# A change to a kernel

A Trainium2 kernel in raw Bass. Each change is traced through the code before it is run; then its result is given, and at the end why.

## The inputs

From the reference program:

~~~python
kernel_name = 'mk_xattn_ffn_d2_seqx_r8_5f6793'
~~~

The reference program's inputs, by name, type and shape:

~~~text
x: float32 [2, 256, 512]
ctx_4096: float32 [2, 512, 512]
mask_BxSxS2_ff0: float32 [2, 256, 512]
L0_xattn_x1_scale: float32 [1]
L0_xattn_x1_zp: float32 [1]
L0_xattn_x2_scale: float32 [1]
L0_xattn_x2_zp: float32 [1]
L0_ffn_w_gate: float32 [1376, 512]
L0_ffn_w_up: float32 [1376, 512]
L0_ffn_w_down: float32 [512, 1376]
L1_xattn_wq: float32 [512, 4096]
L1_xattn_wk: float32 [512, 1024]
L1_xattn_wv: float32 [512, 1024]
L1_xattn_wo: float32 [4096, 512]
L1_ffn_gate_w: float32 [1376, 512]
L1_ffn_up_w: float32 [1376, 512]
L1_ffn_down_w: float32 [512, 1376]
L1_ffn_gate_scale: float32 []
L1_ffn_up_scale: float32 []
L1_ffn_down_scale: float32 []
~~~

## The kernel

This version passes the check below. Parts that the changes do not touch are left out, as marked.

~~~python
from contextlib import ExitStack
import numpy as np
import concourse.bass as bass
from concourse import mybir
ALU = mybir.AluOpType
ACT = mybir.ActivationFunctionType
AX = mybir.AxisListType
F32 = mybir.dt.float32
F32R = mybir.dt.float32r
BF16 = mybir.dt.bfloat16
FP8 = mybir.dt.float8e4
U32 = mybir.dt.uint32
U16 = mybir.dt.uint16
I32 = mybir.dt.int32
P = 128
BATCH, SEQ, D, CTX = 2, 256, 512, 512
TOK = BATCH * SEQ
NT = TOK // P
KD = D // P
CTOK = BATCH * CTX
NCT = CTOK // P
NH, NKV, DH = 32, 8, 128
INTER = 1376
NI = -(-INTER // P)
IPAD = NI * P
BLK = 32
# ... lines 27 to 29 left out
NCH = NFULL + 1
CH = MXT * D
# ... lines 32 to 51 stand in the diff
FLOOR = 1.5 * 2.0 ** 20
HALF = 2 * D
NSLOT = 4
NRAW = 3
# ... lines 56 to 58 left out
NTILE = 4
# ... lines 60 to 62 left out
        self.sem, self.n = sem, 0
# ... lines 64 to 66 left out
def after(eng, sem, value):
    if isinstance(value, int) and value <= 0:
        return
    eng.wait_ge(sem, value)
# ... lines 71 to 74 left out
def build(nc, x, ctx_rows, ctx_cols, mask, scalars, ident, rope_k, rope_q, mxw, mxw_last,
          wk, wv, wq, wo, gate_w, up_w, down_w, k_scr, v_scr, out):
    with ExitStack() as ctx:
        def sem(name):
            return ctx.enter_context(nc.semaphore(name))
        def sb(name, shape, dt, scope=ctx):
            return scope.enter_context(nc.sbuf_tensor(name, shape, dt))
        ps = ctx.enter_context(nc.psum_tensor("ps", [P, 8 * 512], F32))
        psb = ps[:].bitcast(BF16)
        def bank(n, cols=512):
            return ps[:, n * 512:n * 512 + cols]
        def query_bank(head):
            return bank(7 if isinstance(head, int) and head == 1 else 6)
        def project_bank(V, i):
            return bank(6 if isinstance(V, int) and V == NUNIT - 1 and i == 1 else 7)
        def bank16(n, cols):
            return psb[:, n * 1024:n * 1024 + cols]
        X = sb("X", [P, NT, D], F32)
        ropeK = sb("ropeK", [P, 2, CTX], F32)
# ... lines 94 to 101 left out
        var_eps = sb("var_eps", [P, NT], F32)
        rstd = sb("rstd", [P, NT], F32)
# ... lines 104 to 110 stand in the diff
            mx_raw = sb("mx_raw", [P, NRAW, CH], F32, a)
            mx_w = sb("mx_w", [P, 2, CH], BF16, a)
            mx_q = sb("mx_q", [P, 2, CH], BF16, a)
# ... lines 114 to 120 stand in the diff
            rs1 = sb("rs1", [P, 2, NT], F32, a)
            col = sb("col", [P, D], F32, a)
            f6_amax = sb("f6_amax", [P, 64], F32, a)
            f6_e = sb("f6_e", [P, 64], F32, a)
            f6_r = sb("f6_r", [P, 64], F32, a)
            with ExitStack() as b:
# ... lines 127 to 133 stand in the diff
                silu0 = sb("silu0", [P, 2, 512], F32, b)
                int0 = sb("int0", [P, IPAD], F32, b)
                f6 = sb("f6", [P, NT * D], FP8, b)
# ... lines 137 to 152 stand in the diff
            wo_raw = sb("wo_raw", [P, 2, D], F32, a)
# ... lines 154 to 168 stand in the diff
            int1s = sb("int1s", [P, 2, 2, 512], F32R, a)
# ... lines 170 to 181 stand in the diff
        ln_step = sem("ln_step")
        ln_ready = sem("ln_ready")
        quant_step = sem("quant_step")
        q1_ready, q2_ready = sem("q1_ready"), sem("q2_ready")
        q2_scaled, q2_rounded, q2_clipped = sem("q2_scaled"), sem("q2_rounded"), sem("q2_clipped")
        q1_scaled, q1_rounded, q1_clipped = sem("q1_scaled"), sem("q1_rounded"), sem("q1_clipped")
# ... lines 188 to 194 stand in the diff
        k_sums, k_cosed, k_swapped = sem("k_sums"), sem("k_cosed"), sem("k_swapped")
        k_sined, k_roped, k_copied = sem("k_sined"), sem("k_roped"), sem("k_copied")
        key_cosed, key_sined, key_roped = sem("key_cosed"), sem("key_sined"), sem("key_roped")
        k_stored = [sem(f"k_stored{i}") for i in range(NSLOT)]
        k0_stored = sem("k0_stored")
        v_sums, v_copied = sem("v_sums"), sem("v_copied")
        v_stored = [sem(f"v_stored{i}") for i in range(NSLOT)]
        f6_step, f6_clipped = sem("f6_step"), sem("f6_clipped")
        gu_sums, silu_ready, inter_ready = sem("gu_sums"), sem("silu_ready"), sem("inter_ready")
# ... lines 204 to 224 left out
        g1_sums, u1_sums, silu1_ready, int1_ready = sem("g1_sums"), sem("u1_sums"), sem("silu1_ready"), sem("int1_ready")
        int1h_ready, int1_split = sem("int1h_ready"), sem("int1_split")
# ... lines 227 to 233 stand in the diff
                rotation += [("l", 0, 0), ("l", 0, 1), ("l", 0, 2)]
            if i == L0_AT:
                rotation += [("l", 1, 0), ("l", 1, 1), ("l", 1, 2)]
# ... lines 237 to 247 stand in the diff
                return keys_out(i, j)
            if kind == "v":
                return v_copied, VALUES.index((i, j)) + 1
            if kind == "q":
# ... lines 252 to 255 left out
        def _(sp):
            def mx_load(i):
                after(sp, mx_free, 2 * (i - NRAW + 1))
                if i == NFULL:
                    sp.dma_start(mx_raw[:, i % NRAW, 0:D], mxw_last).then_inc(mx_in[i % NRAW], 16)
# ... lines 261 to 268 stand in the diff
                sp.dma_start(k_scr[i, b], k_st[:, slot]).then_inc(k_stored[slot], 16)
            def value_store(i, n):
                seq = VALUES.index((i, n))
                sp.wait_ge(v_copied, seq + 1)
                sp.dma_start(v_scr[4 * n:4 * n + 4, :, i].rearrange("g p c -> p g c"),
                             v_st[:, seq % NSLOT].rearrange("p (g c) -> p g c", g=4)).then_inc(v_stored[seq % NSLOT], 16)
            def stores(units):
                for kind, i, j in units:
                    if kind == "k":
# ... lines 278 to 319 stand in the diff
                sp.wait_ge(k_stored[slot], 16 * ((9 - slot + NSLOT - 1) // NSLOT))
                sp.wait_ge(v_stored[slot], 16 * 2 * NCT // NSLOT)
# ... lines 322 to 341 left out
            def unit(U, u, g):
# ... lines 343 to 354 left out
            keys_load(0, 0)
            sp.dma_start(mask_sb[:], mask.rearrange("(t p) c -> p t c", p=P)).then_inc(mask_in, 16)
# ... lines 357 to 363 stand in the diff
                key_store(i, b)
            sp.wait_ge(ffn0_done, NT)
            for U in range(4):
                unit(U, U, 0)
                if U == 0:
                    key_store(*LATE_KEYS[4])
            for slot in range(NSLOT):
                sp.wait_ge(k_stored[slot], 16 * ((2 * NKV - 2 - slot + NSLOT - 1) // NSLOT))
            with sp.Fori(1, NKV - 1) as g:
                for u in range(4):
                    unit(4 * g + u, u, g)
# ... lines 375 to 377 left out
            for U in range(NUNIT - 4, NUNIT):
                unit(U, U % 4, NKV - 1)
# ... lines 380 to 393 left out
        def _(pe):
            mm = nc.tensor.matmul
# ... lines 396 to 400 left out
            def turn_quantised(turn):
                for h in range(2):
                    n = take(("q", turn, h))
                    for k in range(2):
                        for t in range(NT):
                            last = nc.tensor.transpose(bank16(n, HALF)[:, k * TOK + t * P:k * TOK + (t + 1) * P],
                                                       q1[:, t, (2 * h + k) * P:(2 * h + k + 1) * P], idb[:])
                    last.then_inc(q1_turned, 1)
            def attention0(b):
                pe.wait_ge(q2_ready, b + 1)
                n = take(("l", b, 0))
                for k in range(KD):
                    last = mm(bank(n), ones[:], q2[:, 4 * b + k], start=(k == 0), stop=(k == KD - 1))
                last.then_inc(l0_sums, 1)
                for t in range(2):
                    n = take(("l", b, t + 1))
                    for k in range(KD):
                        last = mm(bank(n), q1T[:, k, (2 * b + t) * P:(2 * b + t + 1) * P], q2[:, 4 * b + k], start=(k == 0), stop=(k == KD - 1))
                    last.then_inc(l0_sums, 1)
            def mx_turn(i, h):
# ... lines 421 to 423 left out
                for t in range(1 if i == NFULL else 2):
                    for k in range(KD):
                        lo = t * D + k * P
# ... lines 427 to 447 stand in the diff
            def project_context(units):
# ... lines 449 to 463 stand in the diff
                if 0 < i < NFULL - 1:
                    mx_turn(i - 1, 1)
# ... lines 466 to 476 left out
            pe.wait_ge(*keys_out(5, 0))
# ... lines 478 to 480 left out
            def gate_up_slice(t, c):
# ... lines 482 to 485 left out
                for m in range(2):
                    for k in range(KD):
                        last = mm(bank(4 + 2 * (n % 2) + m, w).rearrange("p (t c) -> p t c", c=P), q1T[:, k, t * P:(t + 1) * P],
                                  WT[:, m * NI + lo:m * NI + hi, k * P:(k + 1) * P], start=(k == 0), stop=(k == KD - 1))
                last.then_inc(gu_sums, 1)
# ... lines 491 to 493 left out
            def turn_inter(t):
                pe.wait_ge(intq_ready, t + 1)
                after(pe, intT_ready, t)
                for c in range(NI):
                    last = nc.tensor.transpose(bank16(0, IPAD)[:, c * P:(c + 1) * P], int_q[:, t % 2, c * P:(c + 1) * P], idb[:])
                last.then_inc(intq_turned, 1)
# ... lines 500 to 506 stand in the diff
                        pe.wait_ge(ffn0_done, 3)
                    if n == 3:
# ... lines 509 to 511 left out
                key_part(i, b, LATE_BANK[n], parts)
            def down(t):
                pe.wait_ge(intT_ready, t + 1)
                if t == 1:
                    pe.wait_ge(*keys_out(*LATE_KEYS[0]))
                after(pe, ffn0_done, t - 1)
                for c in range(NI):
                    last = mm(bank(2 + t % 2), int_T[:, t % 2, c * P:(c + 1) * P], WT[:, 2 * NI + c], start=(c == 0), stop=(c == NI - 1))
                last.then_inc(down_sums, 1)
# ... lines 521 to 546 left out
            def turn_rows():
                for t in range(NT):
                    if t == NT - 1:
                        late_keys(3, range(KD))
                    pe.wait_ge(ln_ready, 2 * NT + t + 1)
                    for k in range(KD):
# ... lines 553 to 562 stand in the diff
                    return
# ... lines 564 to 569 left out
                if isinstance(U, int) and n == 1:
                    pe.wait_ge(*keys_out(*LATE_KEYS[3]))
                cols = slice(b * SEQ + (j % 2) * P, b * SEQ + (j % 2) * P + P)
                three(bank(j % 2), [qt[:, pair, hh, s, cols] for s in range(2)], [kt[:, s, b] for s in range(2)],
                      True, True).then_inc(scores, 1)
            def turn_probs(U, u, j):
# ... lines 576 to 583 left out
                for k in range(4):
                    last = nc.tensor.transpose(bank(2 + i % 2)[:, k * P:(k + 1) * P], prob[:, i, k * P:(k + 1) * P], idf[:])
                last.then_inc(p_turned, 1)
            def weigh(U, u, j, g):
# ... lines 588 to 596 left out
                last = three(bank(4 + v % 2), [vt[:, s, b, k] for s in range(2)], [pT[:, v % 2, s, k] for s in range(2)],
# ... lines 598 to 600 left out
            def query(U, u, j):
# ... lines 602 to 604 left out
                if j == 1:
                    pe.wait_ge(wq_split, H + 1)
                    first = isinstance(H, int) and H <= 2
                    after(pe, q_cosed, H // 2 if first else H)
                steps = [(k, l, r) for k in range(KD) for l, r in ((0, 0), (0, 1), (1, 0))]
                for n in range(4 * j - 4, 4 * j):
# ... lines 611 to 615 left out
                    last = mm(query_bank(H), wq_sb[:, par, l, k], xt[:, r, k], start=(n == 0), stop=(n == 11))
# ... lines 617 to 654 left out
            def turn_batch(b):
                pe.wait_ge(ln_ready, 3 * NT + 2 * b + 2)
                for k in range(KD):
                    for t in range(2):
                        lo = (k % 2) * SEQ + t * P
                        last = nc.tensor.transpose(bank(HALF_BANK[b] + k // 2)[:, lo:lo + P],
# ... lines 661 to 663 left out
            def gate_up1_batch(c, b):
                pe.wait_ge(fw_split, 2 * c + 1)
                cols = slice(b * SEQ, (b + 1) * SEQ)
                for m, done in ((0, g1_sums), (1, u1_sums)):
                    for k in range(KD):
                        if c == 0 and m == 0:
                            pe.wait_ge(xtl_ready, KD + 2 * b + k // 2 + 1)
                        last = three(bank(2 * m + c)[:, cols], [fw[c][:, m, s, k * P:(k + 1) * P] for s in range(2)],
# ... lines 672 to 674 left out
            def gate_up1(c, p):
                pe.wait_ge(fw_split, 2 * c + 1)
                after(pe, int1_ready, c - 1)
                for m, done in ((0, g1_sums), (1, u1_sums)):
                    for k in range(KD):
                        last = three(bank(2 * m + p), [fw[p][:, m, s, k * P:(k + 1) * P] for s in range(2)],
                                     [xt_again[:, s, k] for s in range(2)], k == 0, k == KD - 1)
                    last.then_inc(done, 1)
            def down1(c, p):
                pe.wait_ge(fw_split, 2 * c + 2)
                pe.wait_ge(int1_split, c + 1)
                for t in range(NT):
                    last = three(bank(4 + t), [int1s[:, p, s, t * P:(t + 1) * P] for s in range(2)],
# ... lines 688 to 703 left out
        def _(act):
            copy = nc.scalar.copy
            def keep_quantised(turn):
                for h in range(2):
                    act.wait_ge(q1_turned, 2 * turn + h + 1)
                    copy(q1T[:, 2 * h:2 * h + 2].rearrange("p k c -> p (k c)"), bank16(rotating(("q", turn, h)), HALF)).then_inc(q1T_ready, 1)
# ... lines 710 to 726 stand in the diff
                copy(k_own[:, b], bank(n)).then_inc(k_copied, 1)
            def copy_values(i, h):
                seq = VALUES.index((i, h))
                act.wait_ge(v_sums, seq + 1)
                slot = seq % NSLOT
                after(act, v_stored[slot], 16 * (seq // NSLOT))
                copy(v_st[:, slot], bank(rotating(("v", i, h)))).then_inc(v_copied, 1)
            def mx_keep(i, h):
                n = 1 if i == NFULL else 2
                act.wait_ge(mx_turned, 2 * i + h + 1)
                copy(WT[:, MXT * i + 2 * h:MXT * i + 2 * h + n].rearrange("p t c -> p (t c)"), bank16(mx_bank(i, h), n * D)).then_inc(mx_kept, 1)
            def mx_lift(i, h):
                n = D if i == NFULL else HALF
                act.wait_ge(mx_scaled, i + 1)
                after(act, mx_free, 2 * (i - 1) + h + 1)
                lo = LIFT_BANK[h] * 512
                nc.scalar.activation(ps[:, lo:lo + n], mx_raw[:, i % NRAW, h * HALF:h * HALF + n], ACT.Abs, scale=LIFT).then_inc(mx_lifted, 1)
            def rows_scale():
                rows = xhat[:].rearrange("p t d -> p (t d)")
                act.wait_ge(ln_ready, NT)
                act.wait_ge(scal_step, 8)
                nc.scalar.activation(rows, rows, ACT.Identity, bias=sc[:, 1:2], scale=sx[:, 0:1]).then_inc(q1_scaled, 1)
                act.wait_ge(q1_scaled, 1)
                nc.scalar.activation(rows, rows, ACT.Identity, bias=sx[:, 6:7]).then_inc(q1_rounded, 1)
# ... lines 751 to 754 left out
            def context_scale(b):
# ... lines 756 to 758 left out
                act.wait_ge(q2_scaled, b + 1)
# ... lines 760 to 791 stand in the diff
                    context_scale(0)
                for unit in STEPS[i][0][2 if i == 1 else 1:]:
                    copy_unit(unit)
                if i == NFULL - 1:
                    break
                mx_lift(i + 1, 1)
# ... lines 798 to 800 left out
                copy_unit(STEPS[i][1][0])
                mx_keep(i - 1, 1)
# ... lines 803 to 808 stand in the diff
                n, w = 3 * t + c, widths[c]
                act.wait_ge(gu_sums, n + 1)
                after(act, inter_ready, n - 1)
                nc.scalar.activation(silu0[:, n % 2, 0:w], bank(4 + 2 * (n % 2), w), ACT.Silu).then_inc(silu_ready, 1)
# ... lines 813 to 815 left out
            def keep_inter(t):
# ... lines 817 to 822 stand in the diff
            silu_slice0(1, 0)
# ... lines 824 to 830 left out
            copy_keys(*LATE_KEYS[0])
# ... lines 832 to 834 left out
            copy_keys(*LATE_KEYS[1])
            keep_inter(NT - 1)
            copy_keys(*LATE_KEYS[2])
# ... lines 838 to 866 left out
            def unit(U, u, g):
                for j in range(4):
                    if j == 0 and within(U + 2, NH):
                        H = U + 2
# ... lines 871 to 876 left out
                    if j == 3 and within(U - 2, NUNIT):
                        V = U - 2
# ... lines 879 to 907 left out
            def silu_slice(c, p):
                act.wait_ge(g1_sums, c + 1)
                after(act, int1_ready, c - 1)
                nc.scalar.activation(silu1[:, p], bank(p), ACT.Silu, scale=sc[:, 4:5]).then_inc(silu1_ready, 1)
            def inter_high(c, p):
                act.wait_ge(int1_ready, c + 1)
                after(act, u1_sums, c + 1)
                copy(int1s[:, p, 0], int1[:, p]).then_inc(int1h_ready, 1)
            for b in range(BATCH):
                for n in range(2):
                    act.wait_ge(xh_turned, KD + 2 * b + n + 1)
                    copy(xt_again[:, 0, 2 * n:2 * n + 2, b * SEQ:(b + 1) * SEQ],
                         bank(HALF_BANK[b] + n).rearrange("p (k c) -> p k c", k=2)).then_inc(xth_ready, 1)
            silu_slice(0, 0)
            inter_high(0, 0)
            with act.Fori(1, (NI + 1) // 2) as it:
                silu_slice(2 * it - 1, 1)
                inter_high(2 * it - 1, 1)
                silu_slice(2 * it, 0)
# ... lines 927 to 939 stand in the diff
            def scale_out(i):
                pool.wait_ge(mx_rounded, i + 1)
                after(pool, mx_turned, 2 * (i - 1))
                n, p, e = width(i), i % 2, i % NRAW
                tt(blocks(mx_w[:, p, 0:n]), blocks(mx_q[:, p, 0:n]), over(mx_e[:, e, 0:n // BLK], n // BLK), ALU.mult).then_inc(mx_ready, 1)
            def fp6_out(dst, n, turn, done):
                pool.wait_ge(f6_clipped, turn + 1)
                tt(blocks(dst), blocks(f6c[:, 0:n]), over(f6_e[:, 0:n // BLK], n // BLK), ALU.mult).then_inc(done, 1)
            def key_rotate(b):
                if b == 0:
                    pool.wait_ge(rk_in, 16)
                pool.wait_ge(k_swapped, b + 1)
                pool.wait_ge(*keys_out(0, b))
                tt(k_swp[:, b], k_swp[:, b], ropeK[:, 1], ALU.mult).then_inc(k_sined, 1)
                tt(k_own[:, b], k_own[:, b], ropeK[:, 0], ALU.mult).then_inc(k_cosed, 1)
# ... lines 955 to 971 stand in the diff
                nc.gpsimd.tensor_scalar(high, raw, 1.0, 1.0, ALU.mult, ALU.mult).then_inc(h_done, 1)
                pool.wait_ge(h_done, count)
                tt(low, raw, high.bitcast(F32), ALU.subtract).then_inc(l_done, 1)
# ... lines 975 to 980 left out
            def unit(U, u, g):
                for j in range(4):
                    V, v, i = (U, u, j - 1) if j else (U - 1, (u - 1) % 4, 3)
                    if within(V, NUNIT):
                        pool.wait_ge(inverse, 4 * V + i + 1)
                        pool.sem_inc(pool_past_wait, 1)
                        nc.gpsimd.tensor_scalar(prob[:, i], prob[:, i], rinv[:, i:i + 1], 1.0, ALU.mult, ALU.mult).then_inc(probs, 1)
# ... lines 988 to 1014 left out
            def split_early(U, j):
# ... lines 1016 to 1026 left out
                low = tt(fw[c][:, m, 1], ffn_raw[:, c, m], fw[c][:, m, 0].bitcast(F32), ALU.subtract)
# ... lines 1028 to 1063 left out
        def _(dve):
# ... lines 1065 to 1080 left out
            def standardise(lo, hi):
                dve.wait_ge(ln_step, ln.n)
                var, r, step = var_eps[:, lo:hi], rstd[:, lo:hi], newton[:, lo:hi]
# ... lines 1084 to 1112 left out
            def clip_context(b):
                dve.wait_ge(q2_rounded, b + 1)
                rows_b = rows(ctx_f[:, 4 * b:4 * b + 4])
                ts(rows_b, rows_b, ROUND, ROUND + 255.0, ALU.max, ALU.min).then_inc(q2_clipped, 1)
            def sum_rows():
                dve.wait_ge(q1_ready, NT)
                chain(quant, ts(rs1[:, 1], rs1[:, 0], sx[:, 3:4], None, ALU.mult))
            def attention0(b):
                dve.wait_ge(l0_sums, 3 * b + 1)
                ts(col[:], bank(rotating(("l", b, 0))), sx[:, 5:6], sx[:, 2:3], ALU.add, ALU.mult).then_inc(l0_read, 1)
                dve.wait_ge(l0_read, 3 * b + 1)
                for t in range(2):
                    dve.wait_ge(l0_sums, 3 * b + t + 2)
                    stt(xhat[:, 2 * b + t], bank(rotating(("l", b, t + 1))), rs1[:, 1, 2 * b + t:2 * b + t + 1], col[:], ALU.add, ALU.add).then_inc(l0_read, 1)
                dve.wait_ge(l0_read, 3 * b + 3)
                for t in range(2 * b, 2 * b + 2):
                    stt(X[:, t], xhat[:, t], sx[:, 4:5], X[:, t], ALU.mult, ALU.add).then_inc(l0_done, 1)
            def width(i):
                return D if i == NFULL else CH
# ... lines 1132 to 1145 stand in the diff
                lo = LIFT_BANK[h] * 1024
                lifted = psb[:, lo:lo + 2 * n].rearrange("p (n h) -> p n h", h=2)[:, :, 1]
                dve.wait_ge(mx_lifted, 2 * i + h + 1)
                stt(v, lifted, FLOOR, v, ALU.max, ALU.add).then_inc(mx_added, 1)
                dve.wait_ge(mx_added, 2 * i + h + 1)
                after(dve, mx_ready, i - 1)
                stt(mx_q[:, p, h * HALF:h * HALF + n], lifted, FLOOR, v, ALU.max, ALU.subtract).then_inc(mx_free, 1)
            def mx_clip(i):
                p, n = i % 2, width(i)
                dve.wait_ge(mx_free, 2 * i + (1 if i == NFULL else 2))
                ts(mx_q[:, p, 0:n], mx_q[:, p, 0:n], 1.5, -1.5, ALU.min, ALU.max).then_inc(mx_rounded, 1)
            def fp6(src, n):
                m = n // BLK
                chain(f6s, nc.vector.tensor_reduce(f6_amax[:, 0:m], blocks(src), AX.X, ALU.max, apply_absolute_value=True))
                chain(f6s, ts(f6_amax[:, 0:m], f6_amax[:, 0:m], 2.0 ** -100, None, ALU.max))
                chain(f6s, ts(f6_amax[:, 0:m].bitcast(U32), f6_amax[:, 0:m].bitcast(U32), EXP_MASK, None, ALU.bitwise_and))
# ... lines 1162 to 1247 left out
            def unit(U, u, g):
                for j in range(4):
# ... lines 1250 to 1268 left out
                    if j == 0 and within(U + 2, NH):
                        H = U + 2
# ... lines 1271 to 1399 left out
~~~

## The check

Each version is built for the chip and then run in the instruction-level simulator with its race detector on. The run must end, and the outputs must be finite and agree with the reference within bounds. A version can fail by a data race, a semaphore race, a deadlock, NaN or inf, wrong values, a read of memory that it has not written, or a refusal by the build. The simulator fills memory that was never written with NaN and refuses most reads of bytes that still belong to an earlier tile. The race detector takes semaphore waits and drains, with what follows from them, as order. Queue order serves between TensorE's matmuls and transposes, except in the row-tile case below; on another engine it does not order a compute instruction's write after an earlier compute instruction's read, whatever the distance. It also counts as data races, when nothing orders them, two engines on one PSUM bank and 32-partition quadrant, reads included; two matmuls from different row tiles of one tiling mode into one bank and quadrant; and two Pool instructions in which different Q7 cores both read or both write the same 16 partitions, the cores being counted from each operand's start partition. A wait on an engine's compute instruction covers its earlier compute instructions. Most reads of SBUF or PSUM bytes last written under another tensor's name are refused, padding included.

## Change 1, to the kernel above

~~~diff
--- before.py
+++ after.py
@@ -32,20 +32,21 @@
 ROW_BANKS = [4, 5, 0, 7]
 HALF_BANK = (0, 4)
 STEPS = (
-    ([("v", 0, 0), ("v", 1, 0), ("v", 2, 0), ("v", 3, 0)], [("k", 0, 1)]),
-    ([("v", 0, 1), ("v", 1, 1), ("k", 1, 0)], [("k", 1, 1)]),
-    ([("v", 2, 1), ("k", 2, 0)], [("v", 3, 1)]),
-    ([("k", 2, 1), ("v", 4, 0)], [("v", 4, 1)]),
-    ([("k", 3, 0), ("k", 3, 1)], [("v", 5, 0)]),
-    ([("v", 5, 1), ("k", 4, 0)], [("k", 4, 1)]),
-    ([("v", 6, 0), ("v", 6, 1)], [("v", 7, 0)]),
-    ([("v", 7, 1), ("k", 5, 0)], []),
+    ([("v", 0, 0), ("v", 1, 0), ("v", 2, 0), ("v", 3, 0)], [("v", 4, 0)]),
+    ([("v", 5, 0), ("v", 6, 0), ("v", 7, 0)], [("v", 0, 1)]),
+    ([("v", 1, 1), ("v", 2, 1)], [("v", 3, 1)]),
+    ([("v", 4, 1), ("v", 5, 1)], [("v", 6, 1)]),
+    ([("v", 7, 1), ("k", 0, 0)], [("k", 1, 0)]),
+    ([("k", 0, 1), ("k", 1, 1)], [("k", 2, 0)]),
+    ([("k", 2, 1), ("k", 3, 0)], [("k", 3, 1)]),
+    ([("k", 4, 0), ("k", 4, 1), ("k", 5, 0)], []),
 )
 LATE_KEYS = ((5, 1), (6, 0), (6, 1), (7, 0), (7, 1))
 LATE_BANK = (3, 6, 2, 1, 3)
 VALUES = [unit[1:] for step in STEPS for part in step for unit in part if unit[0] == "v"]
-KEYS_AT = {1: 2, 2: 3, 4: 4, 5: 5}
+KEYS = [unit[1:] for step in STEPS for part in step for unit in part if unit[0] == "k"] + list(LATE_KEYS)
 Q_AT, L0_AT = 1, 4
+V_LAST = 4
 EXP_MASK = 0x7F800000
 ROUND = 1.5 * 2.0 ** 23
 LIFT = 2.0 ** 22
@@ -104,7 +105,7 @@
         newton = sb("newton", [P, NT], F32)
         with ExitStack() as a:
             ctxT = sb("ctxT", [P, KD, CTOK], F32, a)
-            wk_sb = sb("wk_sb", [P, 2, KD, DH], F32, a)
+            wk_01 = sb("wk_01", [P, 2, KD, DH], F32, a)
             k_st = sb("k_st", [P, NSLOT, CTX], F32, a)
             wv_sb = sb("wv_sb", [P, KD, NKV * DH], F32, a)
             v_st = sb("v_st", [P, NSLOT, 512], F32, a)
@@ -114,7 +115,6 @@
             mx_amax = sb("mx_amax", [P, CH // BLK], F32, a)
             mx_e = sb("mx_e", [P, NRAW, CH // BLK], F32, a)
             mx_r = sb("mx_r", [P, NRAW, CH // BLK], F32, a)
-            sb("pad", [P, 64], F32, a)
             WT = sb("WT", [P, NMX, D], BF16, a)
             q1 = sb("q1", [P, NT, D], BF16, a)
             q1T = sb("q1T", [P, KD, TOK], BF16, a)
@@ -127,7 +127,6 @@
                 ctx_f = sb("ctx_f", [P, NCT, D], F32, b)
                 q2 = sb("q2", [P, NCT, D], BF16, b)
             with ExitStack() as b:
-                sb("skip_ctx_f", [P, NCT, D], F32, b)
                 k_swp = sb("k_swp", [P, 2, CTX], F32, b)
                 k_own = sb("k_own", [P, 2, CTX], F32, b)
             with ExitStack() as b:
@@ -137,16 +136,26 @@
                 f6c = sb("f6c", [P, NT * D], BF16, b)
                 int_q = sb("int_q", [P, 2, IPAD], BF16, b)
                 int_T = sb("int_T", [P, 2, IPAD], BF16, b)
+                wk_hi01 = sb("wk_hi01", [P, 2, KD, DH], F32R, b)
+        with ExitStack() as a:
+            ctx_lo = sb("ctx_lo", [P, KD, CTOK], F32R, a)
+            wk_lo01 = sb("wk_lo01", [P, 2, KD, DH], F32R, a)
+            sb("skip_k", [P, NSLOT * CTX], F32, a)
+            ctx_hi = sb("ctx_hi", [P, KD, CTOK], F32R, a)
+            with ExitStack() as b:
+                wk_23 = sb("wk_23", [P, 2, KD, DH], F32, b)
+            wk_lo23 = sb("wk_lo23", [P, 2, KD, DH], F32R, a)
+            wk_hi23 = sb("wk_hi23", [P, 2, KD, DH], F32R, a)
         with ExitStack() as a:
             wo_sb = sb("wo_sb", [P, 2, 2, 2, D], F32R, a)
             ffn_raw = sb("ffn_raw", [P, 2, 3, D], F32, a)
-            mask_sb = sb("mask_sb", [P, NT, CTX], F32, a)
-            xt = sb("xt", [P, 2, KD, TOK], F32R, a)
+            pT = sb("pT", [P, 2, 2, 4, 512], F32R, a)
+            vt = sb("vt", [P, 2, 2, 4, DH], F32R, a)
             kr = sb("kr", [P, 2, CTX], F32, a)
             kr_swp = sb("kr_swp", [P, 2, CTX], F32, a)
             vr = sb("vr", [P, 2, 4, DH], F32, a)
+            mask_sb = sb("mask_sb", [P, NT, CTX], F32, a)
             kt = sb("kt", [P, 2, 2, CTX], F32R, a)
-            vt = sb("vt", [P, 2, 2, 4, DH], F32R, a)
             wq_raw = sb("wq_raw", [P, 2, KD, DH], F32, a)
             wq_sb = sb("wq_sb", [P, 2, 2, KD, DH], F32R, a)
             ropeQ = sb("ropeQ", [P, 2, SEQ], F32, a)
@@ -154,15 +163,14 @@
             oT = sb("oT", [P, 2, 2, 512], F32R, a)
             q_cos = sb("q_cos", [P, TOK], F32, a)
             q_swp = sb("q_swp", [P, TOK], F32, a)
-            pT = sb("pT", [P, 2, 2, 4, 512], F32R, a)
+            xt = sb("xt", [P, 2, KD, TOK], F32R, a)
             prob = sb("prob", [P, NTILE, CTX], F32, a)
             qt = sb("qt", [P, 2, 2, 2, TOK], F32R, a)
             nmax = sb("nmax", [P, NTILE], F32, a)
             rsum = sb("rsum", [P, NTILE], F32, a)
             rinv = sb("rinv", [P, NTILE], F32, a)
         with ExitStack() as a:
-            sb("skip_raw_mask", [P, 8 * D + 6 * D + NT * CTX], F32, a)
-            xt_again = sb("xt_again", [P, 2, KD, TOK], F32R, a)
+            sb("skip_wo_raw_p_v", [P, 8 * D + 6 * D + 16 * 512 + 4 * 4 * DH], F32, a)
             fw_odd = sb("fw_odd", [P, 3, 2, D], F32R, a)
             silu1 = sb("silu1", [P, 2, 512], F32, a)
             int1 = sb("int1", [P, 2, 512], F32, a)
@@ -170,12 +178,17 @@
             fw_even = sb("fw_even", [P, 3, 2, D], F32R, a)
             fw = (fw_even, fw_odd)
             res = sb("res", [P, NT, D], F32, a)
+            sb("skip_o_q", [P, 5 * 512], F32, a)
+            xt_again = sb("xt_again", [P, 2, KD, TOK], F32R, a)
         x_in, id_in, sc_in = sem("x_in"), sem("id_in"), sem("sc_in")
         ctx_in = [sem(f"ctx_in{i}") for i in range(2)]
-        ctxT_in = [sem(f"ctxT_in{i}") for i in range(2)]
-        wv_in = [sem(f"wv_in{i}") for i in range(2)]
+        ctxT0_in = [sem(f"ctxT0_in{k}") for k in range(KD)]
+        wv0_in = [sem(f"wv0_in{k}") for k in range(KD)]
+        ctxT1_in, wv1_in = sem("ctxT1_in"), sem("wv1_in")
+        ctx_high, ctx_split = sem("ctx_high"), sem("ctx_split")
+        wk_high, wk_split = sem("wk_high"), sem("wk_split")
         rk_in = sem("rk_in")
-        wk_in = [sem(f"wk_in{i}") for i in range(2)]
+        wk_in = [sem(f"wk_in{i}") for i in range(4)]
         mx_in = [sem(f"mx_in{i}") for i in range(NRAW)]
         consts_ready = sem("consts_ready")
         scal_step = sem("scal_step")
@@ -188,7 +201,8 @@
         q1_turned, q1T_ready = sem("q1_turned"), sem("q1T_ready")
         l0_sums, l0_read = sem("l0_sums"), sem("l0_read")
         l0_done = sem("l0_done")
-        mxa_step, mx_lifted, mx_added = sem("mxa_step"), sem("mx_lifted"), sem("mx_added")
+        mx_peak, mx_expo = sem("mx_peak"), sem("mx_expo")
+        mx_lifted, mx_added = sem("mx_lifted"), sem("mx_added")
         mx_scale, mx_scaled, mx_rounded = sem("mx_scale"), sem("mx_scaled"), sem("mx_rounded")
         mx_free = sem("mx_free")
         mx_ready, mx_turned, mx_kept = sem("mx_ready"), sem("mx_turned"), sem("mx_kept")
@@ -227,7 +241,7 @@
         d1_sums, res_ready, stored = sem("d1_sums"), sem("res_ready"), sem("stored")
         rotation = []
         for i in range(NFULL):
-            rotation += STEPS[i][0] + STEPS[i][1]
+            rotation += STEPS[i][0][1 if i == 0 else 0:] + STEPS[i][1]
             if i == Q_AT:
                 rotation += [("q", 0, 0), ("q", 0, 1)]
             if i == L0_AT - 1:
@@ -237,11 +251,18 @@
         rotation += [("q", 1, 0), ("q", 1, 1)]
         place = {unit: n for n, unit in enumerate(rotation)}
         def rotating(unit):
+            if unit == ("v", 0, 0):
+                return 0
             return ROTATE[place[unit] % len(ROTATE)]
         def mx_bank(i, h):
             return 2 if i in (NFULL - 2, NFULL - 1) and h == 1 else 0
         def keys_out(i, b):
-            return k_copied, 2 * i + b + 1
+            return k_copied, KEYS.index((i, b)) + 1
+        def keys_summed(i, b):
+            return k_sums, KEYS.index((i, b)) + 1
+        def wk_parts(i):
+            raw, high, low = (wk_01, wk_hi01, wk_lo01) if i % 4 < 2 else (wk_23, wk_hi23, wk_lo23)
+            return raw[:, i % 2], high[:, i % 2], low[:, i % 2]
         def drained(unit):
             kind, i, j = unit
             if kind == "k":
@@ -261,8 +282,9 @@
                 else:
                     sp.dma_start(mx_raw[:, i % NRAW], mxw[i]).then_inc(mx_in[i % NRAW], 16)
             def k_load(i):
-                after(sp, k_sums, 2 * (i - 1))
-                sp.dma_start(wk_sb[:, i % 2], wk[i]).then_inc(wk_in[i % 2], 16)
+                if i >= 4:
+                    sp.wait_ge(*keys_summed(i - 4, 1))
+                sp.dma_start(wk_parts(i)[0], wk[i]).then_inc(wk_in[i % 4], 16)
             def key_store(i, b):
                 slot = (2 * i + b - 2) % NSLOT
                 sp.wait_ge(*keys_out(i, b))
@@ -278,42 +300,50 @@
                         key_store(i, j)
                     else:
                         value_store(i, j)
-            def ctxT_load(b):
-                sp.dma_start(ctxT[:, :, b * CTX:(b + 1) * CTX], ctx_cols[:, b * CTX:(b + 1) * CTX].rearrange("(k p) c -> p k c", p=P)).then_inc(ctxT_in[b], 16)
-            def wv_load(n):
-                sp.dma_start(wv_sb[:, :, n * 512:(n + 1) * 512],
-                             wv[:, n * 512:(n + 1) * 512].rearrange("(k p) c -> p k c", p=P)).then_inc(wv_in[n], 16)
+            def slice_load(k):
+                sp.dma_start(ctxT[:, k, 0:CTX], ctx_cols[k * P:(k + 1) * P, 0:CTX]).then_inc(ctxT0_in[k], 16)
+                sp.dma_start(wv_sb[:, k, 0:512], wv[k * P:(k + 1) * P, 0:512]).then_inc(wv0_in[k], 16)
             def ctx_load(b):
                 rows = slice(b * CTX, (b + 1) * CTX)
                 sp.dma_start(ctx_f[:, 4 * b:4 * b + 4], ctx_rows[rows, :].rearrange("(t p) d -> p t d", p=P)).then_inc(ctx_in[b], 16)
-            k_load(0)
-            ctxT_load(0)
             sp.dma_start(X[:], x.rearrange("(t p) d -> p t d", p=P)).then_inc(x_in, 16)
+            slice_load(0)
             sp.dma_start(sc[:], scalars).then_inc(sc_in, 16)
-            wv_load(0)
+            slice_load(1)
             mx_load(0)
+            slice_load(2)
+            slice_load(3)
             mx_load(1)
             sp.dma_start(idf[:], ident).then_inc(id_in, 16)
-            ctxT_load(1)
-            sp.dma_start(ropeK[:], rope_k).then_inc(rk_in, 16)
-            wv_load(1)
+            sp.dma_start(ctxT[:, :, CTX:CTOK], ctx_cols[:, CTX:CTOK].rearrange("(k p) c -> p k c", p=P)).then_inc(ctxT1_in, 16)
             mx_load(2)
-            k_load(1)
             ctx_load(0)
+            sp.dma_start(wv_sb[:, :, 512:1024], wv[:, 512:1024].rearrange("(k p) c -> p k c", p=P)).then_inc(wv1_in, 16)
             stores(STEPS[0][0])
             mx_load(NRAW)
             ctx_load(1)
+            k_load(0)
+            k_load(1)
+            sp.dma_start(ropeK[:], rope_k).then_inc(rk_in, 16)
+            stores(STEPS[0][1])
             for i in range(1, NFULL):
-                if i in KEYS_AT:
-                    k_load(KEYS_AT[i])
                 if i + NRAW <= NFULL:
                     mx_load(i + NRAW)
-                if i == 1:
+                if i == V_LAST + 1:
+                    for slot in range(NSLOT):
+                        sp.wait_ge(v_stored[slot], 16 * 2 * NCT // NSLOT)
+                    k_load(2)
+                    k_load(3)
+                stores([unit for part in STEPS[i] for unit in part if unit[:2] != ("k", 0)])
+                if i == V_LAST + 1:
+                    k_load(4)
+                    k_load(5)
+                if i == V_LAST + 2:
                     for b in range(2):
                         sp.wait_ge(k_roped, b + 1)
                         sp.dma_start(k_scr[0, b], k_own[:, b]).then_inc(k0_stored, 16)
-                stores(STEPS[i][0] + STEPS[i][1])
-            k_load(6)
+                    k_load(6)
+            k_load(7)
             sp.wait_ge(mx_turned, 2 * NFULL + 1)
             sp.wait_ge(k0_stored, 32)
             for slot in range(NSLOT):
@@ -357,7 +387,6 @@
             keys_load(0, 1)
             values_load(0, 0)
             values_load(0, 1)
-            k_load(7)
             wq_load(2, 0)
             wq_load(3, 1)
             for i, b in LATE_KEYS[:4]:
@@ -427,21 +456,35 @@
                         last = nc.tensor.transpose(bank16(n, HALF)[:, lo:lo + P],
                                                    mx_w[:, i % 2, h * HALF + lo:h * HALF + lo + P], idb[:])
                 last.then_inc(mx_turned, 1)
+            def three(out_ap, left, right, first, final):
+                mm(out_ap, left[0], right[0], start=first, stop=False)
+                mm(out_ap, left[0], right[1], start=False, stop=False)
+                return mm(out_ap, left[1], right[0], start=False, stop=final)
             def key_part(i, b, n, parts):
+                pe.wait_ge(wk_split, i + 1)
+                _, high, low = wk_parts(i)
+                cols = slice(b * CTX, (b + 1) * CTX)
                 for k in parts:
-                    last = mm(bank(n), wk_sb[:, i % 2, k], ctxT[:, k, b * CTX:(b + 1) * CTX], start=(k == 0), stop=(k == KD - 1))
+                    if (i, b) in ((0, 0), (0, 1)) and k % 2 == 0:
+                        pe.wait_ge(ctx_split, 2 * b + k // 2 + 1)
+                    last = three(bank(n), [high[:, k], low[:, k]], [ctx_hi[:, k, cols], ctx_lo[:, k, cols]], k == 0, k == KD - 1)
                 if parts[-1] == KD - 1:
                     last.then_inc(k_sums, 1)
-            def keys(i, b, n):
-                pe.wait_ge(wk_in[i % 2], 16 * (i // 2 + 1))
-                if i == 0:
-                    pe.wait_ge(ctxT_in[b], 16)
-                key_part(i, b, n, range(KD))
+            def first_values():
+                units = STEPS[0][0]
+                for k in range(KD):
+                    pe.wait_ge(ctxT0_in[k], 16)
+                    pe.wait_ge(wv0_in[k], 16)
+                    for unit in units:
+                        i = unit[1]
+                        last = mm(bank(rotating(unit)), ctxT[:, k, i * P:(i + 1) * P], wv_sb[:, k, 0:512], start=(k == 0), stop=(k == KD - 1))
+                        if k == KD - 1:
+                            last.then_inc(v_sums, 1)
             def values(i, h, n):
-                if VALUES.index((i, h)) in (0, 4):
-                    pe.wait_ge(wv_in[h], 16)
-                if i == 4:
-                    pe.wait_ge(ctxT_in[1], 16)
+                if (i, h) == (0, 1):
+                    pe.wait_ge(wv1_in, 16)
+                if (i, h) == (4, 0):
+                    pe.wait_ge(ctxT1_in, 16)
                 for k in range(KD):
                     last = mm(bank(n), ctxT[:, k, i * P:(i + 1) * P], wv_sb[:, k, h * 512:(h + 1) * 512], start=(k == 0), stop=(k == KD - 1))
                 last.then_inc(v_sums, 1)
@@ -449,15 +492,16 @@
                 for kind, i, j in units:
                     n = take((kind, i, j))
                     if kind == "k":
-                        keys(i, j, n)
+                        key_part(i, j, n, range(KD))
                     else:
                         values(i, j, n)
-            keys(0, 0, 0)
+            first_values()
             for i in range(NFULL):
-                project_context(STEPS[i][0])
+                if i > 0:
+                    project_context(STEPS[i][0])
                 if i == 1:
                     pe.wait_ge(consts_ready, 2)
-                    pe.wait_ge(*keys_out(0, 0))
+                    pe.wait_ge(v_copied, 1)
                 if 0 < i < NFULL - 1:
                     mx_turn(i - 1, 0)
                 project_context(STEPS[i][1])
@@ -500,7 +544,6 @@
             def late_keys(n, parts):
                 i, b = LATE_KEYS[n]
                 if parts[0] == 0:
-                    pe.wait_ge(wk_in[i % 2], 16 * (i // 2 + 1))
                     if n == 1:
                         pe.wait_ge(inter_ready, 3 * NT)
                     if n == 2:
@@ -553,10 +596,6 @@
                         last = nc.tensor.transpose(bank(ROW_BANKS[k])[:, t * P:(t + 1) * P], xhat[:, t, k * P:(k + 1) * P], idf[:])
                         if t == NT - 1:
                             last.then_inc(xh_turned, 1)
-            def three(out_ap, left, right, first, final):
-                mm(out_ap, left[0], right[0], start=first, stop=False)
-                mm(out_ap, left[0], right[1], start=False, stop=False)
-                return mm(out_ap, left[1], right[0], start=False, stop=final)
             turn_rows()
             def score(U, u, j, g):
                 if not within(U, NUNIT):
@@ -710,17 +749,15 @@
             def key_bank(i, b):
                 if (i, b) in LATE_KEYS:
                     return LATE_BANK[LATE_KEYS.index((i, b))]
-                if (i, b) == (0, 0):
-                    return 0
                 return rotating(("k", i, b))
             def copy_keys(i, b):
-                act.wait_ge(k_sums, 2 * i + b + 1)
+                act.wait_ge(*keys_summed(i, b))
                 seq = 2 * i + b - 2
                 slot = seq % NSLOT
                 after(act, k_stored[slot], 16 * (seq // NSLOT))
                 copy(k_st[:, slot], bank(key_bank(i, b))).then_inc(k_copied, 1)
             def swap(b):
-                act.wait_ge(k_sums, b + 1)
+                act.wait_ge(*keys_summed(0, b))
                 n = key_bank(0, b)
                 copy(k_swp[0:64, b], ps[64:128, n * 512:(n + 1) * 512])
                 copy(k_swp[64:128, b], ps[0:64, n * 512:(n + 1) * 512]).then_inc(k_swapped, 1)
@@ -760,32 +797,42 @@
                 nc.scalar.activation(rows, rows, ACT.Identity, bias=sx[:, 6:7]).then_inc(q2_rounded, 1)
             def context_keep(b):
                 act.wait_ge(q2_clipped, b + 1)
-                if b == 0:
-                    act.wait_ge(k0_stored, 32)
                 nc.scalar.activation(q2[:, 4 * b:4 * b + 4].rearrange("p t d -> p (t d)"), ctx_f[:, 4 * b:4 * b + 4].rearrange("p t d -> p (t d)"),
                                      ACT.Identity, bias=sx[:, 7:8]).then_inc(q2_ready, 1)
             def copy_unit(unit):
                 kind, i, j = unit
-                if kind == "k":
+                if kind == "k" and i == 0:
+                    swap(j)
+                elif kind == "k":
                     copy_keys(i, j)
                 else:
                     copy_values(i, j)
-            swap(0)
+            def context_high(b):
+                act.wait_ge(v_sums, NCT * (b + 1))
+                cols = slice(b * CTX, (b + 1) * CTX)
+                for k in range(0, KD, 2):
+                    copy(ctx_hi[:, k:k + 2, cols], ctxT[:, k:k + 2, cols]).then_inc(ctx_high, 1)
+            def weights_high(i):
+                raw, high, _ = wk_parts(i)
+                act.wait_ge(wk_in[i % 4], 16 * (i // 4 + 1))
+                copy(high, raw).then_inc(wk_high, 1)
+            rows_scale()
+            mx_lift(0, 0)
+            mx_lift(0, 1)
             copy_values(0, 0)
             copy_values(1, 0)
-            mx_lift(0, 0)
-            mx_lift(0, 1)
-            rows_scale()
-            copy_values(2, 0)
             act.wait_ge(id_in, 16)
             copy(idb[:], idf[:]).then_inc(consts_ready, 1)
             mx_lift(1, 0)
+            copy_values(2, 0)
+            mx_lift(1, 1)
             copy_values(3, 0)
-            mx_lift(1, 1)
-            swap(1)
             rows_keep()
+            copy_values(4, 0)
             for i in range(1, NFULL):
                 copy_unit(STEPS[i][0][0])
+                if i == V_LAST:
+                    context_high(1)
                 mx_lift(i + 1, 0)
                 if i == 1:
                     copy_unit(STEPS[i][0][1])
@@ -803,6 +850,20 @@
                 if i == Q_AT:
                     keep_quantised(0)
                     context_scale(1)
+                if i == V_LAST - 2:
+                    context_high(0)
+                if i == V_LAST - 1:
+                    weights_high(0)
+                    weights_high(1)
+                if i == V_LAST:
+                    weights_high(2)
+                if i == V_LAST + 1:
+                    weights_high(3)
+                    weights_high(4)
+                if i == V_LAST + 2:
+                    weights_high(5)
+            weights_high(6)
+            weights_high(7)
             keep_quantised(1)
             widths = [512, 512, 384]
             def silu_slice0(t, c):
@@ -817,6 +878,7 @@
                 act.wait_ge(intq_turned, t + 1)
                 after(act, down_sums, t - 1)
                 copy(int_T[:, t % 2], bank16(0, IPAD)).then_inc(intT_ready, 1)
+            act.wait_ge(k0_stored, 32)
             silu(0)
             mx_keep(NFULL - 2, 0)
             mx_keep(NFULL - 2, 1)
@@ -927,13 +989,18 @@
                 inter_high(2 * it, 0)
         @block.gpsimd
         def _(pool):
-            tt = nc.gpsimd.tensor_tensor
+            tt, ts = nc.gpsimd.tensor_tensor, nc.gpsimd.tensor_scalar
             blocks = lambda ap: ap.rearrange("p (n b) -> p n b", b=BLK)
             over = lambda ap, n: ap.unsqueeze(2).to_broadcast([P, n, BLK])
             nc.gpsimd.memset(ones[:], 1.0).then_inc(consts_ready, 1)
             def width(i):
                 return D if i == NFULL else CH
+            def exponents(i):
+                n, p = width(i) // BLK, i % NRAW
+                pool.wait_ge(mx_expo, i + 1)
+                ts(mx_r[:, p, 0:n].bitcast(I32), mx_e[:, p, 0:n].bitcast(I32), -1.0, -(2.0 ** 24), ALU.mult, ALU.add).then_inc(mx_scale, 1)
             def scale_in(i):
+                exponents(i)
                 pool.wait_ge(mx_scale, i + 1)
                 n, p = width(i), i % NRAW
                 tt(blocks(mx_raw[:, p, 0:n]), blocks(mx_raw[:, p, 0:n]), over(mx_r[:, p, 0:n // BLK], n // BLK), ALU.mult).then_inc(mx_scaled, 1)
@@ -955,17 +1022,42 @@
                 pool.wait_ge(k_sined, b + 1)
                 pool.wait_ge(k_cosed, b + 1)
                 tt(k_own[:, b], k_own[:, b], k_swp[:, b], ALU.add).then_inc(k_roped, 1)
+            def context_low(b):
+                if b == 0:
+                    pool.wait_ge(v_sums, VALUES.index((3, 1)) + 1)
+                cols = slice(b * CTX, (b + 1) * CTX)
+                for k in range(0, KD, 2):
+                    pool.wait_ge(ctx_high, 2 * b + k // 2 + 1)
+                    tt(ctx_lo[:, k:k + 2, cols], ctxT[:, k:k + 2, cols], ctx_hi[:, k:k + 2, cols].bitcast(F32), ALU.subtract).then_inc(ctx_split, 1)
+            def weights_low(i):
+                raw, high, low = wk_parts(i)
+                pool.wait_ge(wk_high, i + 1)
+                tt(low, raw, high.bitcast(F32), ALU.subtract).then_inc(wk_split, 1)
             scale_in(0)
             scale_in(1)
-            key_rotate(0)
             for i in range(NFULL):
                 if i + 2 <= NFULL:
                     scale_in(i + 2)
                 if i == L0_AT + 2:
                     fp6_out(q1[:].rearrange("p t d -> p (t d)"), NT * D, 0, q1_ready)
                 scale_out(i)
-                if i == 0:
+                if i == V_LAST - 2:
+                    context_low(0)
+                if i == V_LAST - 1:
+                    weights_low(0)
+                    context_low(1)
+                    weights_low(1)
+                if i == V_LAST:
+                    weights_low(2)
+                    key_rotate(0)
+                if i == V_LAST + 1:
+                    weights_low(3)
+                    weights_low(4)
                     key_rotate(1)
+                if i == V_LAST + 2:
+                    weights_low(5)
+            weights_low(6)
+            weights_low(7)
             scale_out(NFULL)
             def split(high, low, raw, h_done, l_done, count):
                 pool.sem_inc(pool_past_wait, 1)
@@ -1132,14 +1224,13 @@
             def mx_peaks(i):
                 p, n = i % NRAW, width(i)
                 dve.wait_ge(mx_in[p], 16 * (i // NRAW + 1))
-                nc.vector.tensor_reduce(mx_amax[:, 0:n // BLK], blocks(mx_raw[:, p, 0:n]), AX.X, ALU.max, apply_absolute_value=True).then_inc(mxa_step, 1)
+                after(dve, mx_expo, i)
+                nc.vector.tensor_reduce(mx_amax[:, 0:n // BLK], blocks(mx_raw[:, p, 0:n]), AX.X, ALU.max, apply_absolute_value=True).then_inc(mx_peak, 1)
             def mx_exponents(i):
                 p, m = i % NRAW, width(i) // BLK
                 after(dve, mx_ready, i - NRAW + 1)
-                dve.wait_ge(mxa_step, 2 * i + 1)
-                ts(mx_e[:, p, 0:m].bitcast(U32), mx_amax[:, 0:m].bitcast(U32), EXP_MASK, 0x80000000, ALU.bitwise_and, ALU.bitwise_or).then_inc(mxa_step, 1)
-                dve.wait_ge(mxa_step, 2 * i + 2)
-                ts(mx_r[:, p, 0:m].bitcast(I32), mx_e[:, p, 0:m].bitcast(I32), -1.0, -(2.0 ** 24), ALU.mult, ALU.add).then_inc(mx_scale, 1)
+                dve.wait_ge(mx_peak, i + 1)
+                ts(mx_e[:, p, 0:m].bitcast(U32), mx_amax[:, 0:m].bitcast(U32), EXP_MASK, 0x80000000, ALU.bitwise_and, ALU.bitwise_or).then_inc(mx_expo, 1)
             def mx_round(i, h):
                 p, n = i % 2, D if i == NFULL else HALF
                 v = mx_raw[:, i % NRAW, h * HALF:h * HALF + n]
~~~

### Trace

Step 1. Hunks in order.
- `STEPS`, `KEYS`, `V_LAST`: values come first, keys later; new key counts.
- First scope: `wk_sb` becomes `wk_01`; `pad` and `skip_ctx_f` go; `wk_hi01` is appended.
- New overlay scope: `ctx_lo`, `wk_lo01`, `skip_k`, `ctx_hi`, `wk_23`/`wk_lo23`, `wk_hi23`.
- Attention scope reordered: `pT`, `vt` early; `mask_sb`, `kt`, `wq_raw`, `wq_sb`, `ropeQ`, `xt` later. Last scope follows with `skip_wo_raw_p_v`, `skip_o_q`.
- Semaphores: per-slice loads, `ctx_high`/`ctx_split`, `wk_high`/`wk_split`, four `wk_in`, `mx_peak`/`mx_expo`.
- `rotation` drops `("v",0,0)`; `keys_out`/`keys_summed` use `KEYS`.
- SP: new load order; the late `k_load(7)` moves up. PE: `first_values`, `three` in `key_part`.
- ACT: `context_high`, `weights_high`, swaps inside `copy_unit`; `k0_stored` wait moves to before `silu(0)`.
- Pool: `exponents`, `context_low`, `weights_low`, later `key_rotate`. DVE loses `mx_r`.

Step 2. Offsets of the first scope, in bytes from its base. `ctxT` 0–16384, `wk_01` to 20480, `k_st` to 28672, `wv_sb` to 45056, `v_st` to 53248. With eight full steps and NMX = 33, CH is 2048, so `mx_raw` runs to 77824, `mx_w` to 86016, `mx_q` to 94208, `mx_amax`/`mx_e`/`mx_r` to 96000. `WT` is 33*512*2 = 33792 bytes, 96000–129792. Then `q1`, `q1T`, `rs1`, `col`, `f6_*` to 140832.

Step 3. Does `ctx_hi` destroy `wv_sb`? It sits at 28672–45056, exactly on it. `context_high(0)` writes columns 0:512, the h=0 weights, after `v_sums >= 8`; the first eight entries of `VALUES` are all h=0. `context_high(1)` waits for 16. Both halves are dead by then.

Step 4. `ctx_lo` lies on `ctxT` and is formed in place. Batch 0 waits `VALUES.index((3, 1)) + 1` = 12, so rows 0..3 are finished for both halves. Batch 1 waits `ctx_high` 3, behind `v_sums` 16. PE waits `ctx_split` 1, 2 for batch 0 and 3, 4 for batch 1. Each byte is read under its writer's name.

Step 5. `wk_23` and `wk_lo23` are 45056–49152, `wk_hi23` to 53248, on `v_st`. SP waits 64 on every `v_stored` before `k_load(2)`. Reuse: `k_load(4)` waits `keys_summed(0, 1)`, and `k_load(6)` waits `keys_summed(2, 1)`. `weights_high` waits the new load, so PE is past the old halves. This holds.

Step 6. Can the queues deadlock? Pool at i=3 blocks in `context_low(1)` for ACT's `context_high(1)` at i=4. ACT before that point needs `v(7,1)` and lifts through 4; `scale_in(4)` ran at Pool i=2. PE's `mx_turn(3)` needs `scale_out(3)`, issued before the block. ACT at i=4 ends on `weights_high(2)`, needing SP's i=5 `k_load(2)`. That follows `mx_load(8)`, which needs `mx_free` 12: lift 5 is issued in ACT's i=4 and `scale_in(5)` in Pool's i=3. `k(1,0)` needs `wk_split` 2, which Pool reaches after `context_high(1)`. `weights_high(4)` waits on `k_load(4)`, after stores of `k(1,1)` and `k(2,0)`; the latter needs `weights_low(2)`, issued at Pool i=4. No cycle appears.

Step 7. `mx_r` on Pool: its rewrite for i waits `mx_expo` i+1; DVE issued that after `mx_ready >= i-2`, so `scale_out(i-3)` and the earlier `scale_in(i-3)` are complete. Values such as 2^31 - e*2^23 - 2^24 are multiples of 2^23, exact in fp32.

Step 8. `k_swp`/`k_own` now lie on `ctx_f` batch 0, 8192 bytes. `swap(0)` waits the key sum; `rotation` places `("l",0,*)` before `k(0,0)`, and `attention0(0)` waits `q2_ready`, so ACT's reads of those rows are finished. `silu0` is behind `k0_stored` 32. `wk_hi01` starts 27136 above the inner base, beyond `q2`'s end at 24576. The scope grows to 172064 bytes, and the visible persistent tensors leave ample room.

Step 9. Attention scope, new offsets. `wo_sb` to 16384, `ffn_raw` to 28672, `pT` to 61440, `vt` to 69632, `kr` to 73728, `kr_swp` to 77824, `vr` to 81920, `mask_sb` to 90112, `kt` to 98304, `wq_raw` 98304–102400, `wq_sb` to 110592, `ropeQ` to 112640. `mask_sb` is on `mx_w`/`mx_q`; SP's `sp.wait_ge(mx_turned, 2 * NFULL + 1)` covers both, since every chunk was scaled before its transpose. `kr` and `vr` are covered too.

Step 10. What protects `WT` from `wq_raw`? In tiles of 1024 bytes from 96000, `wq_raw` covers parts of tiles 2 to 6, gate weights. PE reads them as `WT[:, m * NI + lo:m * NI + hi, ...]` for every t up to 3. Before the change `wq_raw` was 81920–86016 and `ropeQ` ended at 96256, exactly where `WT` began with the 256-byte `pad`. So the query buffers lay wholly on the dead mx area, safe after `mx_turned`.

Step 11. The printed SP order is: `mx_turned` 17, `k0_stored`, `k_stored`, `v_stored`, then `keys_load`, the mask, `values_load`, `wq_load(2, 0)`, `wq_load(3, 1)`, key stores, and only then `sp.wait_ge(ffn0_done, NT)`. None of the printed waits before the query loads covers all of the gate and up matmuls. `mx_turned` 17 says the transposes are done, not that all gate and up matmuls have read `WT`. Removing `k_load(7)` also takes away its wait on a late key sum. The body of `wq_load` and the loads of heads 0 and 1 are left out, so a wait there cannot be excluded; the old addresses needed none for `WT`.

Step 12. Consequence on the printed lines: a DMA writes `wq_raw` while TensorE may still read `WT` tiles 2–6. Bytes arriving first would also make the later read one of another name, but the unordered pair is met as soon as the accesses are compared. A Pool split into `wq_sb`, tiles 6 to 14, and a `ropeQ` load, tiles 14 to 16, would share the exposure.

Step 13. Other moves. `xt` at 129024–145408 touches the last 768 bytes of `WT`, but the last row transpose follows all of ffn0. `pT` lies on `ctx_hi` and `wk_hi23`, which late key (7,1) reads; where that last key is issued against the first `pT` copy is in left-out lines. `xt_again` begins at 69632 + 49152 + 10240 = 129024, matching `xt`; `silu1` and `int1` fall on the mask, which the last unit's scores finish with.

Step 14. Weighing: the key pipeline, its overlays and its semaphores close. The open place is the query weights moved onto live `WT`, with the printed order giving only `mx_turned` before the loads and `ffn0_done` after them. A data race between that DMA and the gate/up matmuls is the forecast; an unseen wait inside the query load is the main way it would pass.

Verdict before the run: it fails with a data race (chance of passing: 40 in 100).

### Result

The version failed with a data race.

~~~text
RaceCondition: Single-core race (core 0)
READ(WT) without proper synchronization with prior op WRITE(wq_raw) that updates wq_in0 to 16, but this READ only waited on wq_in0 >= 0. The prior op is SDMA packets on HWDGE queue of SP (qSPDynamicHW) engines 0,1,2,3,4,5,6,7,8,9,10,11,12,13,14,15 (#60 on engine 0).
Prior Instruction I-163 :  SP DMACopy wait:S[v_stored3]>=64 out=[dt.float32@wq_raw_set:[[1024, 128], [1, 512]]] in=[dt.float32@in_wq_set:[[512, 128], [1, 512]]] queue=qSPDynamicHW mode=Copy oob_is_err=True cce_op=AluOpType.bypass single_packet=False ant_dge_precooked=True  update:S[wq_in0]+=16
Current Instruction I-954 :  PE Matmult wait:S[inter_ready]>=5 out=[dt.float32@ps_set+2048:[[4096, 128], [1, 512]]] in=[dt.bfloat16@WT_set:[[16896, 128], [512, 4], [1, 128]], dt.bfloat16@q1T_set+256:[[2048, 128], [1, 128]]] start_tensor_calc=True stop_tensor_calc=False tile_size=(128, 128) tile_position=(0, 0) 
~~~

## Trying a fix

Steps 10 to 12 found it: I-163, released by `v_stored3` 64, fills `wq_raw` before I-954 reads `WT`. `kt` also crosses 96000. Moving `WT` to 112640 clears every early buffer without guessing where left-out splits run, unlike a later load.

~~~diff
--- before.py
+++ after.py
@@ -116,4 +116,5 @@
             mx_e = sb("mx_e", [P, NRAW, CH // BLK], F32, a)
             mx_r = sb("mx_r", [P, NRAW, CH // BLK], F32, a)
+            sb("pad", [P, 4160], F32, a)
             WT = sb("WT", [P, NMX, D], BF16, a)
             q1 = sb("q1", [P, NT, D], BF16, a)
~~~

The pad is 16640 bytes, so `WT` starts at 112640, where `ropeQ` ends; the overlays below 53248 stay put. `xt` and `prob` now meet more of `WT`, and `prob` and `qt` now reach `q1` and `q1T`, but all three are likely written after ffn0. The scope grows to 188704 bytes, leaving 24288 of 208 KiB for persistent tensors, likely enough. The first `pT` copy against late key (7, 1) remains unseen. Chance of passing: 70 in 100.

The patched version passed the check.

The run confirms that the larger pad cures the race and that the build accepts the grown scope; the patched version was not run on a chip. The patch adds no wait and keeps the new pipeline, giving up 16640 bytes per partition. "clears every early buffer" rests on a guess: `wo_raw` starts at 112640, on `WT`, and its load is left out. The hunks were not tested alone.

## Why change 1 failed

The rule, from the message and the code, is that overlapping accesses by two engines, or by a DMA and an engine, at least one of them a write, need an order through waits or drains, whatever names the bytes carry. Before the change `wq_raw` lay at 81920–86016, on `mx_w`, whose last reads `mx_turned` 17 covers, and `WT` began only where `ropeQ` ended. A chip could be harmed: the Trainium skill's architecture page calls unsynced concurrent access a real hazard, and query weights can replace gate weights before their last read.

The trace in hindsight. Step 10 decided it by recounting offsets, and step 11 found no gate/up wait before the loads; the message names that pair. The result settles the doubt kept in step 11: I-163's own wait is `v_stored3`, so no later wait guarded that load. Step 9 gave `kt` as ending at 98304 without remarking that its last 2304 bytes also lay on `WT`; whether that was ordered was not run by itself. Step 12's exposure of `wq_sb` and `ropeQ` was not run by itself either. The patched version removes all of these overlaps with `WT`. Step 13 rested on left-out lines for `pT`, which stays on `ctx_hi` and passed. Its 768 bytes of `xt` on `WT` become all 16384 in the patched version, which also passed.

To carry over. When hand-laid buffers in overlapping scopes are reordered or a pad is dropped, recompute each moved buffer's byte range. For each moved buffer, check that waits order its first write, by a DMA or by an engine, after the last access to whatever lies beneath it.
